# A change to a kernel

A Trainium2 kernel in raw Bass. Each change is traced through the code before it is run; then its result is given, and at the end why.

## The inputs

From the reference program:

~~~python
kernel_name = 'mk_decoder_preln_d1_seqx_r4_0616a1'
~~~

The reference program's inputs, by name, type and shape:

~~~text
x: float32 [32, 128, 512]
ctx_2048: float32 [32, 128, 512]
L0_attn_Wq: float32 [512, 512]
L0_attn_Wk: float32 [512, 512]
L0_attn_Wv: float32 [512, 512]
L0_attn_Wo: float32 [512, 512]
L0_attn_lq1: float32 [16]
L0_attn_lk1: float32 [16]
L0_attn_lq2: float32 [16]
L0_attn_lk2: float32 [16]
L0_xattn_Wq: float32 [128, 128]
L0_xattn_bq: float32 [128]
L0_xattn_Wk: float32 [128, 128]
L0_xattn_bk: float32 [128]
L0_xattn_Wv: float32 [128, 128]
L0_xattn_bv: float32 [128]
L0_xattn_Wo: float32 [128, 128]
L0_xattn_bo: float32 [128]
L0_ffn_gate_w: float32 [512, 32]
L0_ffn_w_gate: float32 [32, 512, 352]
L0_ffn_w_up: float32 [32, 512, 352]
L0_ffn_w_down: float32 [32, 352, 512]
L0_ffn_sw_gate: float32 [512, 704]
L0_ffn_sw_up: float32 [512, 704]
L0_ffn_sw_down: float32 [704, 512]
~~~

## The kernel

This version passes the check below. Parts that the changes do not touch are left out, as marked.

~~~python
import itertools
import math
import numpy as np
import concourse.bass as bass
from concourse import mybir
from contextlib import ExitStack
NB = 32
BLK = 256
NBLK, NPAIR = 128, 96
NONE = NBLK - NPAIR
UNITS = [u for p in range(NPAIR) for u in [p] + ([NPAIR + p // 3] if p % 3 == 2 else [])]
ROOM = 4096
NROW = 32 * ROOM
LAMBDA_INIT = 0.8 - 0.6 * math.exp(-0.3 * 12)
BIG = 3.0e38
C_ID, C_TRI, C_ONE, C_SEL, C_COS, C_SIN, C_MSK, C_AB, C_BI = 0, 128, 256, 384, 512, 1024, 1536, 2048, 2051
C_BA = C_BI + 1
C_END = C_BA + 32
C_IX, C_QP, C_SP, C_W = C_END + 1, C_END + 2, C_END + 3, C_END + 4
C_HP, C_M2, C_OF, C_HF = C_END + 5, C_END + 6, C_END + 7, C_END + 8
C_N = C_END + 9
NZ = 32 + NB // 2 + 3
NXB, NXA = 6, 8
XL = [len(range(q, NB, NXB)) for q in range(NXB)]
LAG, AHEAD = 12, 14
PRE, TAB = 8, 7
NX, NE, NO, NC = 4, 4, 4, 4
RE, X_SV, X_SG, X_TOK = 80, 0, 32, 64
NTOK = NB * 128
FAR = 1.0e6
f32, f32r, bf16, i32 = mybir.dt.float32, mybir.dt.float32r, mybir.dt.bfloat16, mybir.dt.int32
ALU, ACT, AX = mybir.AluOpType, mybir.ActivationFunctionType, mybir.AxisListType
def drain(g):
    for _ in g:
        pass
def rest(n):
    for _ in range(n):
        yield
def none(*_):
    return iter(())
# ... lines 41 to 95 stand in the diff
def ending(do, part):
    rounds = iter(range(16 * NB + 14, 16 * (NB + 4)))
    for _ in part:
        for n in itertools.islice(rounds, 4):
            cross_round(do, n)
def cross_round(do, n):
    b, r = divmod(n, 16)
    if 0 <= n - LAG < 16 * NB:
        do("score", n - LAG)
    do(*{0: ("keys_of", b, 0), 1: ("maxima", b - 1, 1), 2: ("rotate", b + 1, 0, 0), 3: ("rotate", b + 1, 0, 1),
         4: ("shares", b - 2, 1), 5: ("rotate", b + 1, 1, 0), 6: ("rotate", b + 1, 1, 1), 7: ("sums", b - 1, 0),
         8: ("rank", b - 4), 9: ("maxima", b, 0), 10: ("shares", b - 1, 0), 11: ("turn_g", b - 3), 12: ("keys_of", b, 1),
         13: ("gate", b - 3), 14: ("join", b - 2), 15: ("sums", b - 1, 1)}[r])
    if 0 <= n < 16 * NB:
        do("top", n)
    if r == 0:
        do("expand", b - 2, 1)
        do("stats_g", b - 3)
    if r == 1:
        do("narrow", b - 4)
    if r == 4:
        do("choose", b - 4)
        do("norm_g", b - 3)
        do("total", b + 1, 0)
        do("load_y", b + 2)
    if r == 5:
        do("last", b - 1, 0)
    if r == 6:
        do("copy_v", b - 1, 0)
        do("high", b + 1, 0)
        do("low", b + 1, 0)
    if r == 7:
        do("weights", b - 4)
# ... lines 129 to 163 left out
    piece, at = divmod(n - (16 * NB - 80), 8)
    if at == 0 and 0 <= piece < 8:
# ... lines 166 to 286 left out
p_bo p_xT p_q p_k p_v p_s p_aw p_pv p_oT p_wo p_r p_vx p_tp p_nt p_at p_av p_su p_rc p_wx p_x3 p_g p_rk
p_cnt p_acr p_pl p_x p_gu p_h p_y
a_le a_xT a_qA a_vA a_e a_awT a_sq a_oT a_nt a_nm a_ng a_rc a_hi a_vh a_px a_ox a_x3 a_sg a_xt a_si a_ht a_sp
v_na v_nx v_n3 v_xn v_qB v_kT v_nm v_nb v_cc v_aw v_o v_ms v_on v_x1 v_t
v_top v_r16 v_on2 v_x2 v_rt v_m v_si v_tab v_pl v_wr v_xt v_h v_ht v_y v_sp v_sum v_end
a_ws a_ch a_mh a_oh v_ws l_cl l_ml l_ol
l_xl l_oo
l_na l_nx l_n3 l_tt l_ms l_lo l_tk""".split()
def build(nc, I, out):
    top = ExitStack()
    with top:
        def sb(stack, name, shape, dt=f32):
            return stack.enter_context(nc.sbuf_tensor(name, shape, dt))
# ... lines 300 to 303 left out
        S = {n: top.enter_context(nc.semaphore("s_" + n)) for n in SIGNALS}
        XE = nc.dram_tensor("xs_beside", (NROW, RE), f32, kind="Internal").ap()
        ps = top.enter_context(nc.psum_tensor("ps", [128, 8 * 512], f32))
        def bank(i, a=0, b=512):
            return ps[:, i * 512 + a:i * 512 + b]
# ... lines 309 to 312 left out
        KQ = nc.dram_tensor("kq_parts", (2, 2, 2, 128, 512), f32, kind="Internal").ap()
# ... lines 314 to 335 left out
        idb = sb(ax, "idb", [128, 128], bf16)
# ... lines 337 to 402 left out
        OTH = sb(ax, "OTH", [128, 4, 128], f32r)
        WG0, WD0, WG1, WD1 = place(WG0=([128, 2, 2, 4, 352], f32r), WD0=([128, 2, 3, 512], f32r),
                                   WG1=([128, 2, 2, 4, 352], f32r), WD1=([128, 2, 3, 512], f32r))
        WG, WD = (WG0, WG1), (WD0, WD1)
        cx = sb(ax, "cx", [128, 512])
        xm, xmL = raw_and_low(ax, "xm", [128, 512])
        CXS = sb(ax, "CXS", [128, 2, 2, 512], f32r)
        XMH = sb(ax, "XMH", [128, 512], f32r)
        [kT] = place(kT=([128, 4, 4, 128],))
        T1 = sb(ax, "T1", [128, 2, 2, 512])
        [XTS] = place(XTS=([128, 2, 2, 4, 256], f32r))
        HL = sb(ax, "HL", [128, 2, 2, 2, 512], f32r)
        HI, LO = HL[:, :, :, 0, :], HL[:, :, :, 1, :]
        [WAH] = place(WAH=([128, 2, 4, 512], f32r))
        KS = sb(ax, "KS", [128, 2, 4, 512], f32r)
        qA, qB = place(qA=([128, 4, 4, 128],), qB=([128, 4, 4, 128],))
        QS = sb(ax, "QS", [128, 2, 4, 512], f32r)
        ax.close()
        C = Counts()
        block = top.enter_context(nc.Block())
        @block.tensor
        def _(pe):
            def turn(src, bk):
                for c in range(4):
                    m = pe.transpose(bank(bk, 128 * c, 128 * c + 128), src(c), ident)
                return m
            zero = {"free": None}
            def bank0(signal, count):
                if zero["free"]:
                    pe.wait_ge(*zero["free"])
                zero["free"] = (S[signal], count)
            def three(out_, lh, rh, first, last):
# ... lines 435 to 473 stand in the diff
                                  lambda p: XTS[:, p2 % 2, p, c, :], c == 0, c == 3)
                return e
            def q(n):
                pe.wait_ge(S["l_xl"], 2 * (n // 2) + 2)
                if n < 2:
                    pe.wait_ge(S["v_ws"], 2 * n + 1)
                if n == 1:
                    pe.wait_ge(S["a_qA"], 1)
# ... lines 482 to 496 stand in the diff
                pe.wait_ge(S["l_xl"], b + 1)
                if b == NB - 1:
                    pe.wait_ge(S["a_vA"], b)
                if b == 0:
                    pe.wait_ge(S["d_w"], 128)
                    for hh in range(2):
                        e = pe.matmul(bank(7, 0, 1), WO[:, hh, :], BX[:, 4 + hh:5 + hh], start=(hh == 0), stop=(hh == 1))
                    e.then_inc(S["p_bo"], 1)
                    pe.wait_ge(S["v_ws"], 5)
                for c in range(4):
                    e = three(bank(5), lambda p: XTS[:, b // 2 % 2, p, c, 128 * (b % 2):128 * (b % 2) + 128],
                              lambda p: WBL[:, 0, c, :] if p else WH[:, 0, c, :], c == 0, c == 3)
                e.then_inc(S["p_v"], 1)
            def turned(m):
                pe.wait_ge(S["v_aw"], m + 1)
                bank0("a_awT", m + 1)
                turn(lambda c: aw[:, c, :], 0).then_inc(S["p_aw"], 1)
            def values(m):
                b, u = divmod(m, 4)
                pe.wait_ge(S["a_awT"], m + 1)
                if u == 0:
                    pe.wait_ge(S["a_vA"], b + 1)
                if m:
                    pe.wait_ge(S["v_o"], m)
                else:
                    pe.wait_ge(S["v_set"], 9)
                for j in range(4):
                    h = 4 * (2 * (u // 2) + j % 2) + 2 * (u % 2) + j // 2
                    e = pe.matmul(bank(7, 32 * j, 32 * j + 32), awT[:, j, :], vA[:, b % 2, 32 * h:32 * h + 32],
                                  start=True, stop=True)
                e.then_inc(S["p_pv"], 1)
            def turn_o(b):
                pe.wait_ge(S["v_on"], b + 1)
# ... lines 530 to 553 stand in the diff
                if r % 8 == 0:
                    pe.wait_ge(S["d_s%d" % (2 * d + r // 8)], 192 * (b // 2 + 1))
                if n >= 2:
                    pe.wait_ge(S["v_top"], n - 1)
                for i in range(2):
                    e = pe.matmul(bank(1 + 2 * (n % 2) + i), QS[64 * i:64 * i + 48, d, pp, 128 * qc:128 * qc + 128],
                                  KS[64 * i:64 * i + 48, d, pp, :], start=True, stop=True)
                e.then_inc(S["p_tp"], 1)
            def maxima(b, hh):
                g = 2 * b + hh
                pe.wait_ge(S["v_top"], 8 * g + 8)
                bank0("a_nt", g + 1)
                for qc in range(4):
                    e = pe.transpose(ps[0:4, 128 * qc:128 * qc + 128], NM[:, g % 2, qc, :], ident)
                e.then_inc(S["p_nt"], 1)
            def score(n):
                g, r = divmod(n, 8)
                d, pp, sc = g // 2 % 2, 2 * (g % 2) + r % 2, r // 2
                if r == 0:
                    pe.wait_ge(S["d_nt"], 32 * (g + 1))
                if n == 0:
                    pe.wait_ge(S["d_w"], 160 + 16 * NZ)
                if n:
                    pe.wait_ge(S["a_px"], n)
                for i in range(2):
                    e = pe.matmul(bank(5 + i), KS[64 * i:64 * i + 49, d, pp, 128 * sc:128 * sc + 128],
                                  QS[64 * i:64 * i + 49, d, pp, :], start=True, stop=True)
                e.then_inc(S["p_at"], 1)
                if sc and r % 2 == 1:
                    apply(g, sc - 1)
            def apply(g, sc):
                b, hh = divmod(g, 2)
                pe.wait_ge(S["a_px"], 8 * g + 2 * sc + 2)
# ... lines 587 to 592 left out
                for j in range(4):
                    e = pe.matmul(ps[32 * j:32 * j + 32, 7 * 512:8 * 512], vh[:, b % 2, sc, 4 * hh + j, :],
# ... lines 595 to 599 left out
            def rotate(b, kq, pm):
# ... lines 601 to 604 left out
                if b == 0:
                    pe.wait_ge(S["v_ws"], 9)
# ... lines 607 to 650 left out
            def cross_step(name, b, *at):
# ... lines 652 to 654 left out
                if name in steps and 0 <= b < (16 * NB if name in ("score", "top") else NB):
                    steps[name](b, *at)
            pe.wait_ge(S["d_cst"], 16)
            self_part(self_step, cross_step)
            pe.wait_ge(S["a_e"], 4 * NB)
            pe.wait_ge(S["a_vA"], NB)
            pe.wait_ge(S["v_x1"], NB)
# ... lines 662 to 689 left out
            def s3(n):
# ... lines 691 to 694 left out
                for c in range(3):
                    r = 128 if c < 2 else 96
                    m = pe.transpose(ps[0:r, 6 * 512 + 128 * c:6 * 512 + 128 * c + 128],
# ... lines 698 to 715 left out
            def table():
# ... lines 717 to 724 left out
                pe.transpose(ps[0:1, 0:128], er[:, 0:1], ident)
                pe.transpose(ps[0:1, 128:256], er[:, 1:2], ident).then_inc(S["p_acr"], 1)
# ... lines 727 to 736 left out
        def _(act):
            def copy_x(b):
# ... lines 739 to 742 left out
            def low_xt(b):
                act.wait_ge(S["a_xT"], 2 * b + 1)
                if b >= 4:
                    act.wait_ge(S["p_v"], b - 3)
                    act.wait_ge(S["p_k"], 2 * (b // 2) - 2)
                act.activation(XTS[:, b // 2 % 2, 0, :, 128 * (b % 2):128 * (b % 2) + 128], xT[:, :, :], ACT.Copy).then_inc(S["a_xT"], 1)
            def low_ot(b):
                act.wait_ge(S["a_oT"], 2 * b + 1)
                act.activation(OTH[:, :, :], oT[:, :, :], ACT.Copy).then_inc(S["a_oT"], 1)
            def evict_q(n):
                p2, h = divmod(n, 2)
                act.wait_ge(S["v_qB"], n + 1)
                if p2 >= 2:
                    act.wait_ge(S["p_s"], 8 * (p2 - 1))
                act.activation(qA[:, 2 * (p2 % 2):2 * (p2 % 2) + 2, 2 * h:2 * h + 2, :],
                               bank(5).rearrange("p (c b k) -> p b c k", c=2, b=2), ACT.Copy,
                               scale=CST[:, C_AB:C_AB + 1]).then_inc(S["a_qA"], 1)
            def evict_v(b):
# ... lines 761 to 764 left out
            def exps(m):
                d, u = m % 2, m % 4
                act.wait_ge(S["v_nb"], m + 1)
                if m >= 2:
                    act.wait_ge(S["v_aw"], m - 1)
                sums = ps[:, 512 * (1 + 2 * d):512 * (3 + 2 * d)].rearrange("p (h k) -> p h k", k=128)
                for h in range(8):
                    e = act.activation(PA[:, d, h, :], sums[:, h, :], ACT.Exp, bias=nb4[:, d, h:h + 1], scale=0.25,
                                       accum_out=SU[:, 8 * u + h:8 * u + h + 1])
                e.then_inc(S["a_e"], 1)
            def copy_aw(m):
                act.wait_ge(S["p_aw"], m + 1)
                if m:
                    act.wait_ge(S["p_pv"], m)
                act.activation(awT[:, :, :], bank(0), ACT.Copy).then_inc(S["a_awT"], 1)
            def square(b):
                act.wait_ge(S["v_o"], 4 * b + 4)
                if b:
                    act.wait_ge(S["p_oT"], b)
                act.activation(SQ[:, :, :], OA[:, b % 2, :, :], ACT.Square).then_inc(S["a_sq"], 1)
            def copy_o(b):
                act.wait_ge(S["p_oT"], b + 1)
                if b:
                    act.wait_ge(S["p_wo"], b)
                act.activation(oT[:, :, :], bank(0), ACT.Copy).then_inc(S["a_oT"], 1)
            def begin_qk():
                act.wait_ge(S["d_qk"], 32)
                for h in range(2):
                    for w in range(2):
                        act.activation(WAH[:, w, :, 256 * h:256 * h + 256], WA[:, w, :, 256 * h:256 * h + 256],
                                       ACT.Copy).then_inc(S["a_ws"], 1)
            def begin_a():
                act.wait_ge(S["v_set"], 5)
                act.activation(le[:, :], ls[:, :], ACT.Exp).then_inc(S["a_le"], 1)
                for w in range(2):
                    act.activation(WH[:, w, :, :], WB[:, w, :, :], ACT.Copy).then_inc(S["a_ws"], 1)
# ... lines 801 to 817 stand in the diff
                act.wait_ge(S["p_nt"], g + 1)
                if g:
                    act.wait_ge(S["d_nt"], 32 * g)
                else:
                    act.wait_ge(S["d_w"], 160 + 16 * NZ)
                act.activation(NT[:, :], ps[0:4, 0:512], ACT.Copy).then_inc(S["a_nt"], 1)
            def score(n):
                act.wait_ge(S["p_at"], n + 1)
                if n >= 4:
                    act.wait_ge(S["p_av"], (n - 4) // 2 + 1)
                act.activation(PX[:, n % 4, :, :], ps[:, 5 * 512:7 * 512], ACT.Exp, scale=0.25).then_inc(S["a_px"], 1)
            def high_c(b):
                act.wait_ge(S["d_c"], 16 * (b + 1))
                if b >= 2:
                    act.wait_ge(S["p_vx"], 2 * (b - 1))
                    act.wait_ge(S["p_r"], 4 * (b - 2) + 2)
                act.activation(CXS[:, b % 2, 0, :], cx[:, :], ACT.Copy).then_inc(S["a_ch"], 1)
            def high_m(b):
                act.wait_ge(S["a_nm"], b + 1)
                act.activation(XMH[:, :], xm[:, :], ACT.Copy).then_inc(S["a_mh"], 1)
            def high_o(b, hh):
                act.wait_ge(S["v_on2"], 2 * b + hh + 1)
                if b == 0 and hh == 0:
                    act.wait_ge(S["p_wo"], NB)
                if b >= 2:
                    act.wait_ge(S["p_wx"], b - 1)
                act.activation(OS[:, b % 2, 0, hh, :], on2[:, hh, :], ACT.Copy).then_inc(S["a_oh"], 1)
            def norm_m(b):
                act.wait_ge(S["l_nx"], 3 * b + 3)
                if b:
                    act.wait_ge(S["p_r"], 4 * b)
                act.activation(xm[:, :], XB[:, place_of(b)[0], :], ACT.Identity, bias=sX[:, 0:1], scale=sX[:, 1:2]
                               ).then_inc(S["a_nm"], 1)
# ... lines 851 to 857 left out
            def high(b, kq):
                act.wait_ge(S["l_tt"], 2 * b + kq + 1)
                if b == kq == 0:
                    act.wait_ge(S["p_v"], NB)
                    act.wait_ge(S["p_k"], NB)
# ... lines 863 to 901 left out
            def cross_step(name, b, *at):
# ... lines 903 to 905 left out
                if name in steps and 0 <= b < (16 * NB if name in ("score", "top") else NB):
                    steps[name](b, *at)
# ... lines 908 to 947 left out
            def s2(n):
# ... lines 949 to 952 left out
                else:
                    act.wait_ge(S["v_x1"], NB)
                act.activation(HS[:, q, :], bank(2 + q, 0, 352), ACT.Silu).then_inc(S["a_si"], 1)
            def s3(n):
# ... lines 957 to 960 left out
                for r, a, b in ((128, 0, 256), (96, 256, 384)):
                    e = act.activation(HT[0:r, q, 0, a:b], ps[0:r, 6 * 512 + a:6 * 512 + b], ACT.Copy)
# ... lines 963 to 974 left out
        def _(dve):
# ... lines 976 to 980 left out
            def normed(src, dst, stats, last, final, b):
                dve.wait_ge(S[last], 3 * b + 3)
                dve.tensor_scalar(dst, src, stats[:, 0:1], stats[:, 1:2], ALU.subtract, ALU.mult).then_inc(S[final], 1)
            def stats(b):
# ... lines 985 to 988 left out
            def norm_x(b):
# ... lines 990 to 992 left out
            def tops(m):
                d = m % 2
                dve.wait_ge(S["p_s"], m + 1)
                if m:
                    dve.wait_ge(S["v_nb"], m)
                sums = ps[:, 512 * (1 + 2 * d):512 * (3 + 2 * d)].rearrange("p (h k) -> p h k", k=128)
                dve.tensor_reduce(nm[:, :], sums, AX.X, ALU.max, negate=True).then_inc(S["v_nm"], 1)
                dve.wait_ge(S["v_nm"], m + 1)
                if m >= 2:
                    dve.wait_ge(S["a_e"], m - 1)
                dve.tensor_scalar(nb4[:, d, :], nm[:, :], 0.25, None, ALU.mult).then_inc(S["v_nb"], 1)
            def evict_q(n):
                p2, h = divmod(n, 2)
                dve.wait_ge(S["p_q"], n + 1)
                if p2 >= 2:
                    dve.wait_ge(S["p_s"], 8 * (p2 - 1))
                dve.tensor_scalar(qB[:, 2 * (p2 % 2):2 * (p2 % 2) + 2, 2 * h:2 * h + 2, :],
                                  bank(5).rearrange("p (c b k) -> p b c k", c=2, b=2), CST[:, C_AB + 1:C_AB + 2], None,
                                  ALU.mult).then_inc(S["v_qB"], 1)
            def evict_k(n):
                p2, h = divmod(n, 2)
                dve.wait_ge(S["p_k"], n + 1)
                if p2 >= 2:
                    dve.wait_ge(S["p_s"], 8 * (p2 - 1))
                dve.tensor_copy(kT[:, 2 * (p2 % 2):2 * (p2 % 2) + 2, 2 * h:2 * h + 2, :],
                                bank(6).rearrange("p (c b k) -> p b c k", c=2, b=2)).then_inc(S["v_kT"], 1)
            def weigh(m):
                d, u = m % 2, m % 4
                s1, s2 = SU[:, 8 * u:8 * u + 8:2], SU[:, 8 * u + 1:8 * u + 8:2]
                dve.wait_ge(S["a_e"], m + 1)
# ... lines 1023 to 1037 left out
            def scaled(m):
                b, u = divmod(m, 4)
# ... lines 1040 to 1054 left out
            def norm_o(b):
# ... lines 1056 to 1058 left out
            def add_x(b):
                x = XA[:, b % NXA, :]
                dve.wait_ge(S["p_wo"], b + 1)
                dve.tensor_tensor(x, bank(6), x, ALU.add).then_inc(S["v_x1"], 1)
            def begin_a():
                dve.wait_ge(S["d_w"], 128)
                dve.tensor_tensor(lm[:, :, :], LQ[:, 0:4:2, :], LQ[:, 1:4:2, :], ALU.mult).then_inc(S["v_set"], 1)
                dve.wait_ge(S["v_set"], 4)
                dve.tensor_reduce(ls[:, :], lm[:, :, :], AX.X, ALU.add).then_inc(S["v_set"], 1)
                dve.wait_ge(S["a_le"], 1)
                dve.tensor_tensor(neglam[:, :], le[:, 1:2], le[:, 0:1], ALU.subtract).then_inc(S["v_set"], 1)
                dve.wait_ge(S["v_set"], 6)
                dve.tensor_scalar(neglam[:, :], neglam[:, :], -LAMBDA_INIT, None, ALU.add).then_inc(S["v_set"], 1)
                dve.memset(G[:, :], BIG)
                dve.memset(LM[:, :], BIG)
                dve.memset(RM[:, :, :], 0.0).then_inc(S["v_set"], 1)
                low_b(0)
            def low_b(w):
                dve.wait_ge(S["a_ws"], w + 5)
                dve.tensor_tensor(WBL[:, w, :, :], WB[:, w, :, :], WH[:, w, :, :].bitcast(f32),
                                  ALU.subtract).then_inc(S["v_ws"], 1)
            def begin_o():
                dve.wait_ge(S["p_bo"], 1)
                dve.tensor_tensor(bo[:, :], bank(7, 0, 1), BX[:, 6:7], ALU.add).then_inc(S["v_set"], 1)
                low_b(1)
            def begin_qk():
                for h in range(2):
                    for w in range(2):
                        at = slice(256 * h, 256 * h + 256)
                        dve.wait_ge(S["a_ws"], 2 * h + w + 1)
                        dve.tensor_tensor(WAL[:, w, :, at], WA[:, w, :, at], WAH[:, w, :, at].bitcast(f32),
                                          ALU.subtract).then_inc(S["v_ws"], 1)
            def split_w():
# ... lines 1092 to 1098 stand in the diff
                elif name in ("stats", "norm_x", "evict_q", "evict_k", "mean_square", "norm_o", "add_x") and 0 <= n < NB:
                    if name == "norm_o" and n == 2:
                        split_w()
                    {"stats": stats, "norm_x": norm_x, "evict_q": evict_q, "evict_k": evict_k,
                     "mean_square": mean_square, "norm_o": norm_o, "add_x": add_x}[name](n)
                    if name == "norm_x" and n == 1:
                        begin_qk()
                    if name == "norm_x" and n == 2:
                        begin_a()
                    if name == "evict_k" and n == 1:
                        begin_o()
            def top(n):
                b, r = divmod(n, 16)
                g, p, qc = n // 8, r // 4 % 2, r % 4
                dve.wait_ge(S["p_tp"], n + 1)
                if r % 8 == 0 and g >= 2:
                    dve.wait_ge(S["p_nt"], g - 1)
                bk = 1 + 2 * (n % 2)
                dve.tensor_reduce(NM[:, g % 2, qc, p:4:2], ps[:, 512 * bk:512 * bk + 1024].rearrange("p (i k) -> p i k", k=512),
                                  AX.X, ALU.max, negate=True).then_inc(S["v_top"], 1)
            def stats_m(b):
                q, before = place_of(b)
                dve.wait_ge(S["d_x%d" % q], 16 * (XL[q] + before + 1))
                if b:
                    dve.wait_ge(S["l_nx"], 3 * b)
                statistics(XB[:, q, :], 1, "v_nx", b)
            def stats_g(b):
                dve.wait_ge(S["v_x2"], b + 1)
                if b:
                    dve.wait_ge(S["l_n3"], 3 * b)
                statistics(XB[:, place_of(b)[0], :], 2, "v_n3", b)
            def rotate(b, kq, pm):
# ... lines 1131 to 1136 left out
                if b == kq == pm == 0:
                    dve.wait_ge(S["p_s"], 4 * NB)
# ... lines 1139 to 1218 left out
            def cross_step(name, b, *at):
# ... lines 1220 to 1222 left out
                if name in steps and 0 <= b < (16 * NB if name in ("score", "top") else NB):
                    steps[name](b, *at)
            dve.wait_ge(S["d_cst"], 16)
            dve.tensor_copy(idb[:, :], ident).then_inc(S["v_set"], 1)
# ... lines 1227 to 1278 left out
            def s3(n):
                q = n % 2
                dve.wait_ge(S["a_ht"], n + 1)
                for r, a, b in ((128, 0, 256), (96, 256, 384)):
                    e = dve.tensor_tensor(HT[0:r, q, 1, a:b], ps[0:r, 6 * 512 + a:6 * 512 + b],
# ... lines 1284 to 1315 left out
            def table():
# ... lines 1317 to 1325 left out
                for half in (first, last):
                    dve.tensor_copy(cn[:, half], bank(0, 0, 32)).then_inc(S["v_tab"], 1)
# ... lines 1328 to 1404 left out
                dve.tensor_copy(EB[:, :], ps[0:1, 0:128]).then_inc(S["v_tab"], 1)
                dve.tensor_copy(RB[:, :], ps[0:1, 128:256]).then_inc(S["v_tab"], 1)
                for q, col in enumerate((1, 3)):
                    dve.tensor_scalar(dg[:, q, :], ident, er[:, col:col + 1], None, ALU.mult).then_inc(S["v_pl"], 1)
                yield
                dve.wait_ge(S["p_pl"], 1)
                for i in range(2):
                    if i:
                        dve.wait_ge(S["v_pl"], 5)
                    dve.tensor_scalar(pl[:, 0, :], bank(0, 0, 128), CST[:, C_BI:C_BI + 1], float(128 * i), ALU.add,
                                      ALU.add).then_inc(S["v_pl"], 1)
                    dve.wait_ge(S["v_pl"], 3 * i + 3)
                    dve.tensor_tensor(pl[:, 1, :], pl[:, 0, :], bank(0, 128, 256), ALU.is_ge).then_inc(S["v_pl"], 1)
                    dve.wait_ge(S["v_pl"], 3 * i + 4)
                    dve.scalar_tensor_tensor(out=SLOT[:, i:256:2], in0=pl[:, 0, :], scalar=1.0, in1=pl[:, 1, :],
                                             op0=ALU.add, op1=ALU.mult).then_inc(S["v_pl"], 1)
            cross_part(cross_step)
            ending(cross_step, second_part(none, split, none, rows, s1, s2, s3, s4, table))
        @block.gpsimd
        def _(pool):
            def power(b, which, stats, wait, sem):
                pool.wait_ge(S[wait], 2 * b + 2)
                pool.tensor_scalar(ve[:, which, :], mv[:, which, 1:2], 1e-5, None, ALU.add).then_inc(S[sem], 1)
                pool.wait_ge(S[sem], 3 * b + 1)
                pool.tensor_tensor(stats[:, 1:2], ve[:, which, :], mh[:, 0:1], ALU.pow).then_inc(S[sem], 1)
                pool.wait_ge(S[sem], 3 * b + 2)
                if which == 0:
                    pool.tensor_copy(stats[:, 0:1], mv[:, which, 0:1]).then_inc(S[sem], 1)
                else:
                    pool.tensor_scalar(stats[:, 0:1], mv[:, which, 0:1], stats[:, 1:2], -1.0, ALU.mult,
                                       ALU.mult).then_inc(S[sem], 1)
            def rms(b):
                pool.wait_ge(S["v_ms"], b + 1)
                pool.tensor_scalar(MS[:, :], MS[:, :], 1.0 / 32, 1e-5, ALU.mult, ALU.add).then_inc(S["l_ms"], 1)
                pool.wait_ge(S["l_ms"], 3 * b + 1)
# ... lines 1440 to 1446 stand in the diff
                    rms(n)
                if name == "low_xt" and 0 <= n < NB:
                    pool.wait_ge(S["a_xT"], 2 * n + 2)
                    low, high = (XTS[:, n // 2 % 2, p, :, 128 * (n % 2):128 * (n % 2) + 128] for p in (1, 0))
                    pool.tensor_tensor(low, xT[:, :, :], high.bitcast(f32), ALU.subtract).then_inc(S["l_xl"], 1)
                if name == "low_ot" and 0 <= n < NB:
                    pool.wait_ge(S["a_oT"], 2 * n + 2)
                    pool.tensor_tensor(oTL[:, :, :], oT[:, :, :], OTH[:, :, :].bitcast(f32), ALU.subtract
                                       ).then_inc(S["l_oo"], 1)
            def stats_m(b):
                if b:
                    pool.wait_ge(S["a_nm"], b)
                power(b, 1, sX, "v_nx", "l_nx")
            def stats_g(b):
                if b:
                    pool.wait_ge(S["a_ng"], b)
                power(b, 2, sY, "v_n3", "l_n3")
            def total(b, kq):
                pool.wait_ge(S["v_t"], 4 * b + 2 * kq + 2)
                pool.tensor_tensor(T1[:, kq, 0, :], T1[:, kq, 0, :], T1[:, kq, 1, :], ALU.add).then_inc(S["l_tt"], 1)
            def low(b, kq):
                d = b % 2
                pool.wait_ge(S["a_hi"], 2 * b + kq + 1)
                if b >= 2:
                    pool.wait_ge(S["d_hl%d" % kq], 16 * (b - 1))
                pool.tensor_tensor(LO[:, d, kq, :], T1[:, kq, 0, :], HI[:, d, kq, :].bitcast(f32),
                                   ALU.subtract).then_inc(S["l_lo"], 1)
            def low_c(b):
                pool.wait_ge(S["a_ch"], b + 1)
                pool.tensor_tensor(CXS[:, b % 2, 1, :], cx[:, :], CXS[:, b % 2, 0, :].bitcast(f32),
                                   ALU.subtract).then_inc(S["l_cl"], 1)
            def low_m(b):
# ... lines 1479 to 1498 left out
            def cross_step(name, b, *at):
                steps = {"stats_m": stats_m, "stats_g": stats_g, "total": total, "low": low, "spread": spread,
                         "low_c": low_c, "low_m": low_m, "low_o": low_o, "rows": first_rows}
                if name in steps and 0 <= b < (16 * NB if name in ("score", "top") else NB):
                    steps[name](b, *at)
# ... lines 1504 to 1510 left out
            pool.wait_ge(S["v_x1"], NB)
# ... lines 1512 to 1561 left out
                    out=AC[r % 2][:, :], out_offset=bass.IndirectOffsetOnAxis(ap=TI[:, r % 8:r % 8 + 1], axis=0),
                    in_=YO[:, o % NO, :], in_offset=None, compute_op=ALU.add).then_inc(S["d_o%d" % (o % NO)], 16)
            def load_sum(c):
                if c >= len(C.sums):
                    return
                if c >= NC:
                    pool.wait_ge(S["d_out%d" % (c % NC)], 16 * (c // NC))
                a = C.sums[c]
                for q in range(2):
                    pool.dma_start(CB[:, c % NC, q, :], AC[q][128 * a:128 * a + 128, :]
                                   ).then_inc(S["d_cb%d" % (c % NC)], 16)
            def s4(n):
                kind, a, i, k = ITEMS[n]
                if kind == "m":
                    added(n)
                    if C.row[n] == C.rows - 1:
                        for o in range(len(C.outs) - 2, len(C.outs)):
                            name, count = C.stored(o)
                            pool.wait_ge(S[name], count)
                        for c in range(NC - 1):
                            load_sum(c)
                elif i == 1 and a >= PRE:
                    load_sum(C.sum[a] + NC - 1)
                    if a - PRE < PRE:
                        load_sum(C.sum[a] + NC)
            cross_part(cross_step)
            ending(cross_step, second_part(none, lambda k: rest(12), none, rows, none, none, none, s4, none))
        @block.sync
        def _(sp):
            def load_x(b):
                if b >= NXA:
                    sp.wait_ge(S["d_st%d" % ((b - NXA) % NXB)], 16 * ((b - NXA) // NXB + 1))
                sp.dma_start(XA[:, b % NXA, :], I["x"][b, :, :]).then_inc(S["d_x%d" % (b % NXB)], 16)
# ... lines 1595 to 1601 stand in the diff
                    store_x(n)
                if name == "load_x" and n == 4:
                    zeros()
            def zeros():
                sp.wait_ge(S["l_set"], 2)
                sp.wait_ge(S["d_w"], 128)
                sp.dma_start(XN[NTOK:NTOK + 128, :], zt[:, 0:512]).then_inc(S["d_w"], 16)
                for e in range(32):
                    sp.dma_start(XE[ROOM * e:ROOM * e + BLK, :].rearrange("(p i) d -> p (i d)", i=2), zt[:, 0:2 * RE]
                                 ).then_inc(S["d_w"], 16)
                for i in range(NB // 2):
                    sp.dma_start(AC[1][256 * i:256 * i + 256, :].rearrange("(p i) d -> p (i d)", i=2), zt[:, 0:1024]
                                 ).then_inc(S["d_w"], 16)
                for q in range(2):
                    sp.dma_start(AC[q][NTOK:NTOK + 128, :], zt[:, 0:512]).then_inc(S["d_w"], 16)
            def load_y(b):
                q, before = place_of(b)
                if b == 0:
                    sp.wait_ge(S["d_w"], 128 + 16 * NZ)
                if b >= NB - NXA:
                    sp.wait_ge(S["d_st%d" % (b % NXB)], 16 * (b // NXB + 1))
                if before:
                    sp.wait_ge(S["a_ng"], b - NXB + 1)
                    sp.wait_ge(S["d_xs%d" % (b % 2)], 16 * ((b - NXB) // 2 + 1))
                sp.dma_start(XB[:, q, :], X1[b, :, :]).then_inc(S["d_x%d" % q], 16)
            def load_c(b):
                if b:
                    sp.wait_ge(S["l_cl"], b)
                sp.dma_start(cx[:, :], I["ctx"][b, :, :]).then_inc(S["d_c"], 16)
            def maxima(b, hh):
                sp.wait_ge(S["a_nt"], 2 * b + hh + 1)
                for i in range(2):
# ... lines 1634 to 1647 left out
            def stack(b, kq, hh):
                d = b % 2
                to, done = (KS, QS)[kq], S["d_s%d" % (2 * d + hh)]
                parts = KQ[d, kq, :, :, :].rearrange("r (p i c) t -> i r c p t", i=2, c=16)
                sp.wait_ge(S["d_hl%d" % kq], 16 * (b + 1))
                if b == hh == 0:
                    sp.wait_ge(S["p_s"], 4 * NB)
                    sp.wait_ge(S["p_k"], NB)
# ... lines 1656 to 1659 left out
                for i in range(2):
                    for r, row in ((0, 16 * kq), (1, 16 * kq + 16), (0, 32 * (1 - kq))):
                        sp.dma_start(to[64 * i + row:64 * i + row + 16, d, 2 * hh:2 * hh + 2, :].bitcast(f32),
                                     parts[i, r][:, 2 * hh:2 * hh + 2, :]).then_inc(done, 16)
# ... lines 1664 to 1672 left out
            def cross_step(name, b, *at):
                steps = {"gate": gate, "maxima": maxima, "away": away, "stack": stack, "join": join, "norm_g": norm_g,
                         "load_y": load_y, "load_c": load_c, "land": lambda k, piece: land_shared(k, piece)}
                if name in steps and 0 <= b < (16 * NB if name in ("score", "top") else NB):
                    steps[name](b, *at)
            sp.dma_start(CST[:, :], I["cst"]).then_inc(S["d_cst"], 16)
            load_x(0)
            load_x(1)
            load_x(2)
# ... lines 1682 to 1687 left out
            sp.dma_start(WO[:, :, :], I["wo"]).then_inc(S["d_w"], 16)
# ... lines 1689 to 1692 left out
            def land_shared(k, piece):
                q, s = k % 2, int(SETS[k][1])
                done = S["d_wt%d" % q]
                if k < 2 and piece == 0:
                    sp.wait_ge(S["v_x1"], NB)
# ... lines 1698 to 1702 left out
                elif piece == 2:
# ... lines 1704 to 1787 left out
def laid_out(inputs):
# ... lines 1789 to 1794 left out
    wo = np.zeros((128, 2, 128), np.float32)
    turned = (np.arange(8)[:, None] * 16 + swap[None, :]).ravel()
    for kq, (W, b) in enumerate(((Wk, g["L0_xattn_bk"]), (Wq, g["L0_xattn_bq"]))):
        for pm, r in enumerate((np.arange(128), turned)):
            wx[:, 2 * kq + pm, :] = W[r, :].T
            bx[:, 2 * kq + pm] = b[r]
    for hh in range(2):
        for j in range(4):
            rows = 16 * (4 * hh + j) + np.arange(16)
            wv[:, 128 * hh + 32 * j:128 * hh + 32 * j + 16] = g["L0_xattn_Wv"][rows, :].T
            wo[32 * j:32 * j + 16, hh, :] = g["L0_xattn_Wo"][:, rows].T
            bx[32 * j:32 * j + 16, 4 + hh] = g["L0_xattn_bv"][rows]
    bx[:, 6] = g["L0_xattn_bo"]
    a = {
        "x": g["x"], "ctx": g["ctx_2048"], "cst": constants(), "wx": wx, "wv": wv, "wo": wo, "bx": bx,
# ... lines 1810 to 1828 left out
~~~

## The check

Each version is built for the chip and then run in the instruction-level simulator with its race detector on. The run must end, and the outputs must be finite and agree with the reference within bounds. A version can fail by a data race, a semaphore race, a deadlock, NaN or inf, wrong values, a read of memory that it has not written, or a refusal by the build. The simulator fills memory that was never written with NaN and refuses most reads of bytes that still belong to an earlier tile.

## Change 1, to the kernel above

~~~diff
--- before.py
+++ after.py
@@ -41,55 +41,69 @@
 def place_of(b):
     return b % NXB, b // NXB
 def self_part(do, do_cross):
-    for m in range(-16, 4 * NB + 6):
-        b, u = divmod(m, 4)
-        do("scores", m)
-        do("tops", m)
-        if u == 0:
+    for w in range(-9, 2 * NB + 3):
+        b, odd = divmod(w, 2)
+        e, o = 2 * w, 2 * w + 1
+        late = b - 2 == NB - 1
+        do("scores", w)
+        if odd:
+            do("load_x", b + 5)
+            do("turn_x", b + 4)
+            do("copy_x", b + 4)
+            do("low_xt", b + 4)
+        else:
             do("turn_o", b - 2)
             do("copy_o", b - 2)
+            do("low_ot", b - 2)
+        do("tops", e)
+        do("tops", o)
+        do("values", o - 2)
+        do("scaled", o - 2)
+        if odd:
+            do("v", b + 1)
+            do("wo", b - 2, 0)
+        else:
             do("q", b + 2)
-        if u == 1:
-            do("k", b + 2)
-            if b - 2 == NB - 1:
-                do("wo", b - 2)
-        if u == 2:
-            do("load_x", b + 5)
-            do("v", b + 1)
-        if u == 3:
-            do("turn_x", b + 4)
-            do("copy_x", b + 4)
+            do("k", b + 2, 0)
+            if late:
+                do("wo", b - 2, 0)
+        do("exps", e)
+        do("exps", o)
+        do("weigh", e)
+        if not odd:
+            do("evict_q", b + 2)
+        do("turned", e)
+        do("weigh", o)
+        do("copy_aw", e)
+        if odd:
+            do("wo", b - 2, 1)
             do("evict_v", b + 1)
-            if b - 2 < NB - 1:
-                do("wo", b - 2)
-        do("exps", m)
-        if u == 0:
-            do("low_ot", b - 2)
-        if u == 3:
-            do("low_xt", b + 4)
-        do("weigh", m - 1)
-        do("values", m - 2)
-        do("turned", m - 1)
-        do("copy_aw", m - 1)
-        do("scaled", m - 2)
-        for a, when in ((b - 3, 0), (b - 2, 1)):
-            if u == when and (when == 0 or a == NB - 1):
-                do("add_x", a)
-                do("store_x", a)
-        if u == 1:
-            do("evict_q", b + 2)
+            do("norm_o", b - 1)
+        else:
+            do("k", b + 2, 1)
+            if late:
+                do("wo", b - 2, 1)
+            do("other_q", b + 2)
+            do("evict_k", b + 2)
+            do("norm_x", b + 4)
             do("square", b - 1)
-            do("stats", b + 4)
-        if u == 2:
-            do("evict_k", b + 2)
             do("mean_square", b - 1)
             do("rms", b - 1)
-            do("norm_x", b + 4)
-        if u == 3:
-            do("norm_o", b - 1)
-        if m >= 4 * NB + 6 - AHEAD:
+        do("values", e)
+        do("scaled", e)
+        if e >= 4 * NB + 6 - AHEAD:
             for n in range(2):
-                cross_round(do_cross, 2 * (m - (4 * NB + 6)) + n)
+                cross_round(do_cross, 2 * (e - (4 * NB + 6)) + n)
+        do("turned", o)
+        do("copy_aw", o)
+        if odd or late:
+            do("add_x", b - 2)
+            do("store_x", b - 2)
+        if odd:
+            do("stats", b + 5)
+        if o >= 4 * NB + 6 - AHEAD:
+            for n in range(2):
+                cross_round(do_cross, 2 * (o - (4 * NB + 6)) + n)
 def cross_part(do):
     for n in range(16 * NB + 14):
         cross_round(do, n)
@@ -435,39 +449,40 @@
                 pe.matmul(out_, lh(0), rh(0), start=first, stop=False)
                 pe.matmul(out_, lh(0), rh(1), start=False, stop=False)
                 return pe.matmul(out_, lh(1), rh(0), start=False, stop=last)
-            def scores(m):
-                b, u = divmod(m, 4)
-                d, bk = b % 4, 1 + 2 * (m % 2)
-                if u == 0:
+            def scores(w):
+                b, odd = divmod(w, 2)
+                d, m = b % 4, 2 * w
+                if not odd:
                     pe.wait_ge(S["a_qA"], 2 * (b // 2) + 2)
                     pe.wait_ge(S["v_qB"], 2 * (b // 2) + 2)
                     pe.wait_ge(S["v_kT"], 2 * (b // 2) + 2)
                 if m == 0:
                     pe.wait_ge(S["v_set"], 2)
                 if m >= 2:
-                    pe.wait_ge(S["a_e"], m - 1)
+                    pe.wait_ge(S["a_e"], m)
                 for j in range(4):
-                    for r in range(2):
+                    for r in range(4):
                         at = slice(32 * r, 32 * r + 32)
-                        pe.matmul(ps[32 * j:32 * j + 32, 512 * (bk + r):512 * (bk + r) + 512], idb[at, at],
+                        pe.matmul(ps[32 * j:32 * j + 32, 512 * (1 + r):512 * (1 + r) + 512], idb[at, at],
                                   mkb[at, j, :].unsqueeze(1).broadcast_to([32, 4, 128]), start=True, stop=False,
                                   skip_group_check=True, tile_position=(32 * r, 32 * j))
                 for i in range(2):
                     for hf in range(2):
-                        for r in range(2):
-                            q, j, ct = (qB if hf else qA), 2 * (u % 2) + r, 2 * (u // 2) + i
+                        for j in range(4):
+                            q, ct = (qB if hf else qA), 2 * odd + i
                             col = i * 256 + hf * 128
-                            e = pe.matmul(bank(bk + r, col, col + 128), q[32 * j:32 * j + 32, d, ct, :],
+                            e = pe.matmul(bank(1 + j, col, col + 128), q[32 * j:32 * j + 32, d, ct, :],
                                           kT[32 * j:32 * j + 32, d, ct, :], start=False,
                                           stop=i == 1 and hf == 1, skip_group_check=True)
-                e.then_inc(S["p_s"], 1)
+                            if i == 1 and hf == 1 and j % 2 == 1:
+                                e.then_inc(S["p_s"], 1)
             def turn_x(b):
                 pe.wait_ge(S["v_xn"], b + 1)
                 bank0("a_xT", 2 * b + 1)
                 turn(lambda c: xn[:, 128 * c:128 * c + 128], 0).then_inc(S["p_xT"], 1)
-            def project(bk, w, n):
+            def project(bk, w, n, parts):
                 p2, h = divmod(n, 2)
-                for i in range(2):
+                for i in parts:
                     for c in range(4):
                         e = three(bank(bk, 256 * i, 256 * i + 256),
                                   lambda p: (WAL if p else WAH)[:, w, c, 256 * h + 128 * i:256 * h + 128 * i + 128],
@@ -482,15 +497,18 @@
                     pe.wait_ge(S["v_qB"], 1)
                 if n >= 2:
                     pe.wait_ge(S["a_vA"], n - 1)
-                project(5, 0, n).then_inc(S["p_q"], 1)
-            def k(n):
+                project(5, 0, n, (0, 1)).then_inc(S["p_q"], 1)
+            def k(n, half):
+                if half:
+                    project(6, 1, n, (1,)).then_inc(S["p_k"], 1)
+                    return
                 if n < 2:
                     pe.wait_ge(S["v_ws"], 2 * n + 2)
                 if 0 < n < 5:
                     pe.wait_ge(S["v_kT"], n)
                 if n >= 5:
                     pe.wait_ge(S["v_x1"], n - 4)
-                project(6, 1, n).then_inc(S["p_k"], 1)
+                project(6, 1, n, (0,))
             def v(b):
                 pe.wait_ge(S["a_qA"], min(b + 2, NB))
                 pe.wait_ge(S["v_qB"], min(b + 2, NB))
@@ -530,24 +548,26 @@
                 bank0("a_oT", 2 * b + 1)
                 on = SQ[:, :, :].rearrange("p h d -> p (h d)")
                 turn(lambda c: on[:, 128 * c:128 * c + 128], 0).then_inc(S["p_oT"], 1)
-            def wo(b):
-                pe.wait_ge(S["l_oo"], b + 1)
-                if b + 4 < NB:
-                    pe.wait_ge(S["v_kT"], b + 5)
-                else:
-                    pe.wait_ge(S["v_x1"], b)
-                if b == 0:
-                    pe.wait_ge(S["v_ws"], 6)
-                for c in range(4):
+            def wo(b, half):
+                if half == 0:
+                    pe.wait_ge(S["l_oo"], b + 1)
+                    if b + 4 < NB:
+                        pe.wait_ge(S["v_kT"], b + 5)
+                    else:
+                        pe.wait_ge(S["v_x1"], b)
+                    if b == 0:
+                        pe.wait_ge(S["v_ws"], 6)
+                for c in (2 * half, 2 * half + 1):
                     e = three(bank(6), lambda p: oTL[:, c, :] if p else OTH[:, c, :], lambda p: WBL[:, 1, c, :] if p else WH[:, 1, c, :],
                               c == 0, c == 3)
-                e.then_inc(S["p_wo"], 1)
-            def self_step(name, n):
+                if half:
+                    e.then_inc(S["p_wo"], 1)
+            def self_step(name, n, *at):
                 if name in ("scores", "turned", "values"):
-                    if 0 <= n < 4 * NB:
+                    if 0 <= n < (2 * NB if name == "scores" else 4 * NB):
                         {"scores": scores, "turned": turned, "values": values}[name](n)
                 elif name in ("turn_x", "q", "k", "v", "turn_o", "wo") and 0 <= n < NB:
-                    {"turn_x": turn_x, "q": q, "k": k, "v": v, "turn_o": turn_o, "wo": wo}[name](n)
+                    {"turn_x": turn_x, "q": q, "k": k, "v": v, "turn_o": turn_o, "wo": wo}[name](n, *at)
             def top(n):
                 b, r = divmod(n, 16)
                 d, pp, qc = b % 2, r // 4, r % 4
@@ -801,17 +821,17 @@
             def split_w():
                 for to, src in ((WXH, WX), (WVH, WV), (WOH, WO)):
                     act.activation(to[:], src[:], ACT.Copy).then_inc(S["a_ws"], 1)
-            def self_step(name, n):
+            def self_step(name, n, *at):
                 if name in ("exps", "copy_aw"):
                     if 0 <= n < 4 * NB:
                         {"exps": exps, "copy_aw": copy_aw}[name](n)
-                elif name in ("copy_x", "evict_q", "evict_v", "square", "copy_o", "low_xt", "low_ot") and 0 <= n < NB:
+                elif name in ("copy_x", "other_q", "evict_v", "square", "copy_o", "low_xt", "low_ot") and 0 <= n < NB:
                     if name == "square" and n == 2:
                         split_w()
-                    {"copy_x": copy_x, "low_xt": low_xt, "low_ot": low_ot, "evict_q": evict_q, "evict_v": evict_v, "square": square, "copy_o": copy_o}[name](n)
+                    {"copy_x": copy_x, "low_xt": low_xt, "low_ot": low_ot, "other_q": evict_q, "evict_v": evict_v, "square": square, "copy_o": copy_o}[name](n)
                     if name == "low_xt" and n == 1:
                         begin_qk()
-                    if name == "evict_q" and n == 0:
+                    if name == "other_q" and n == 0:
                         begin_a()
             def maxima(b, hh):
                 g = 2 * b + hh
@@ -1092,7 +1112,7 @@
                 for k, (low, raw, high) in enumerate(((WXL, WX, WXH), (WVL, WV, WVH), (WOL, WO, WOH))):
                     dve.wait_ge(S["a_ws"], k + 7)
                     dve.tensor_tensor(low[:], raw[:], high[:].bitcast(f32), ALU.subtract).then_inc(S["v_ws"], 1)
-            def self_step(name, n):
+            def self_step(name, n, *at):
                 if name in ("tops", "weigh", "scaled"):
                     if 0 <= n < 4 * NB:
                         {"tops": tops, "weigh": weigh, "scaled": scaled}[name](n)
@@ -1440,7 +1460,7 @@
                 pool.tensor_tensor(MR[:, :], MS[:, :], mh[:, :], ALU.pow).then_inc(S["l_ms"], 1)
                 pool.wait_ge(S["l_ms"], 3 * b + 2)
                 pool.tensor_scalar(MR[:, :], MR[:, :], 1.0 - LAMBDA_INIT, None, ALU.mult).then_inc(S["l_ms"], 1)
-            def self_step(name, n):
+            def self_step(name, n, *at):
                 if name == "stats" and 0 <= n < NB:
                     power(n, 0, sA, "v_na", "l_na")
                 if name == "rms" and 0 <= n < NB:
@@ -1595,7 +1615,7 @@
             def store_x(b):
                 sp.wait_ge(S["v_x1"], b + 1)
                 sp.dma_start(X1[b, :, :], XA[:, b % NXA, :]).then_inc(S["d_st%d" % (b % NXB)], 16)
-            def self_step(name, n):
+            def self_step(name, n, *at):
                 if name == "load_x" and 3 <= n < NB:
                     load_x(n)
                 if name == "store_x" and 0 <= n < NB:
~~~

### Trace

1. Hunks in order.
- `self_part`: one trip per pair of heads groups (`w`), with reordered steps. It sets the order in which every engine meets its waits.
- `scores(w)`: two `m` at once, PSUM banks 1-4, two `p_s` increments, wait `a_e >= m`.
- `project`/`q`/`k`: `k` is split in halves over bank 6, with `p_k` on the second half.
- `wo(b, half)`: contraction steps 0,1 then 2,3, bank 6, `p_wo` on the second half.
- PE `self_step`: passes `*at` and bounds `scores` by `2 * NB`.
- ACT `self_step`: the name `other_q` replaces `evict_q`, and its hook runs `begin_a`.
- DVE, Pool and SP `self_step`: accept `*at`.

2. `scores`. For w=0, m=0, `j` 0..3 go to banks 1..4. The last pass (i=1, hf=1) increments `p_s` at j=1 and j=3. `tops(0)` reads from 512*1 to 512*3, banks 1 and 2; `tops(1)` reads banks 3 and 4. Does the first increment come early? The matmuls left after it write banks 3 and 4, and the Trainium skill's TensorE page says matmuls complete in program order, so banks 1 and 2 are finished.
For w=5, m=10: `a_e >= 10` means `exps(9)` is done, so all four banks have been read. For w=63, m=126, `p_s` ends at 128, which equals `4 * NB`. Closed.

3. Row tiles in `scores`. The mask matmul of row tile `32 * r` goes to bank 1+r, and the product of row tile `32 * j` goes to bank 1+j. Distinct row tiles never share a bank, so the row-tile collision closes. The mask now reads `mkb` partitions 64-127; the lines that fill `mkb` are left out, so its contents there cannot be settled.

4. Slots of `qA`, `qB`, `kT`. Eviction waits `p_s >= 8 * (p2 - 1)`. For p2=2, n=4, b=2, w=4: `p_s >= 8` needs `scores(3)`, issued one trip earlier. Closed.

5. Bank 6. `k(5,0)` at w=6 waits `v_x1 >= 1`, so `add_x(0)` has read `wo(0)`. `add_x(0)` is at b=2, w=5. `wo(0,0)` at w=5 waits `v_kT >= 5`, meaning `evict_k(4)` at w=4. Does another group open between the halves? Odd trips hold only `wo` and even trips only `k`. In the late trip b=33, `k(35)` is out of range. `k` half 1 clears bits after half 0 has finished its columns, and the data stays. Closed.

6. X buffers. `load_x(b + 5)` at w=2b+1 waits for the store of b+5-8 = b-3, as `NXA` is 8. `store_x(b-3)` was issued at w=2b-1, earlier on the same queue. Closed. Trip b=3: `load_x(8)` waits for `store_x(0)`, issued at w=5.

7. XTS. `low_xt(b+4)` at w=2b+1 waits `p_v >= b+1`, so `v(b)`, issued at w=2b-1. For b=0, `p_k >= 2` means `k(1,1)` at w=-2. No order of those two waits alone forms a cycle.

8. First trips, setup hooks. `stats(0)` is at w=-9, `norm_x(0)` at w=-8, `turn_x(0)` at w=-7. `norm_x(1)` at w=-6 is followed by DVE `begin_qk`, which waits for ACT `begin_qk` after `low_xt(1)` at w=-5. That needs `turn_x(1)` and `norm_x(1)`, and the latter came before the hook. Closed.
At w=-4, DVE does `evict_q(0)`, `evict_k(0)`, `norm_x(2)`, then `begin_a`, which waits `a_le`. ACT's `begin_a` follows `other_q(0)`, which needs `v_qB >= 1`, already given. Closed.

9. Third hook: `if name == "evict_k" and n == 1: begin_o()`. `evict_k(b + 2)` with n=1 gives b=-1, w=-2. DVE's order in that trip is `evict_q(1)`, `evict_k(1)`, `begin_o()`, then `norm_x(3)`, because `do("evict_k", b + 2)` stands before `do("norm_x", b + 4)`. `begin_o` starts with `dve.wait_ge(S["p_bo"], 1)`. Who increments `p_bo`? In the printed code only PE's `v(0)`, under `if b == 0`: `e.then_inc(S["p_bo"], 1)`. `v(b + 1)` with argument 0 is at b=-1, odd, w=-1.

10. What does PE meet before `v(0)`? After `k(1,1)` of w=-2, trip w=-1 gives `scores(-1)` (out of range), then `do("turn_x", b + 4)` = `turn_x(3)`, then `values(-3)` (out of range), then `v(0)`. `turn_x(3)` begins `pe.wait_ge(S["v_xn"], b + 1)`, that is `v_xn >= 4`. The body of `norm_x` is left out, but the per-block wait and `normed(..., final, b)` show one increment per block. `norm_x(0)`, `(1)`, `(2)` at w=-8, -6, -4 give 3. The fourth is `norm_x(3)`, behind `begin_o` on DVE.

11. Does anything break the ring? PE stands at `v_xn >= 4` and cannot issue `v(0)`. DVE stands at `p_bo >= 1` and cannot issue `norm_x(3)`. Each engine runs its own stream in order, so neither passes its wait.
In the former order, `v(0)` was at b=-1, u=2 and `turn_x(3)` at u=3. PE therefore gave `p_bo` before needing the fourth `v_xn`, while DVE's `evict_k(1)`, `norm_x(3)` order was the same. The move of `turn_x` ahead of `v` closes the ring.

12. Are PE and DVE sure to reach these points? PE's `q(1)` needs `l_xl >= 2`, `v_ws >= 3`, `a_qA >= 1` and `v_qB >= 1`, all supplied by steps before w=-2. `k(1,0)` needs `v_ws >= 4` and `v_kT >= 1`, also supplied. `evict_k(1)` then runs on `p_k >= 2`. Nothing earlier changes the ring.

13. Remaining: `wo` late halves at w=66 write bank 6 once, for block 31, and `add_x(31)` follows in that trip through `odd or late`. The loop ends at w=66, so all blocks are stored. Closed.

14. Weighing: the unseen `mkb` contents are only an open point, and would matter later, at w=0. The ring between `begin_o` and `turn_x(3)` is met at w=-1 on every schedule, before any score is formed. The forecast is a hang: Vector waits for `p_bo`, TensorE for the fourth `v_xn`, and the other engines then stall behind them.

Verdict before the run: it deadlocks (chance of passing: 4 in 100).

### Result

The version deadlocked.

~~~text
DeadlockException: Deadlock detected!
simulate(): machine quiescent with 19 timeline(s) still parked — deadlock:
  core 0 I-176: parked on SemWait { wait: SyncWait { sync_type: semaphore, id: 209, ant_name: Some("s_v_xn"), wait_mode: sem_ge_imm, wait_value: Some(4), wait_reg: None }, receive_overhead_ns: 12 }
  core 0 I-29103: parked on SemWait { wait: SyncWait { sync_type: semaphore, id: 156, ant_name: Some("s_p_xT"), wait_mode: sem_ge_imm, wait_value: Some(4), wait_reg: None }, receive_overhead_ns: 4 }
  core 0 I-38702: parked on SemWait { wait: SyncWait { sync_type: semaphore, id: 155, ant_name: Some("s_p_bo"), wait_mode: sem_ge_imm, wait_value: Some(1), wait_reg: None }, receive_overhead_ns: 7 }
  core 0 I-50790: parked on SemWait { wait: SyncWait { sync_type: semaphore, id: 185, ant_name: Some("s_a_xT"), wait_mode: sem_ge_imm, wait_value: Some(8), wait_reg: None }, receive_overhead_ns: 35 }
[cut]
~~~

## Trying a fix

Steps 9 to 11 found this ring. `s_v_xn` at 4 is TensorE in `turn_x(3)`; `s_p_bo` at 1 is Vector in `begin_o`. `s_p_xT` at 4 and `s_a_xT` at 8 follow from `turn_x(3)`. A repair can issue `v(0)` before that turn.

~~~diff
--- before.py
+++ after.py
@@ -49,4 +49,5 @@
         if odd:
             do("load_x", b + 5)
+            do("v", b + 1)
             do("turn_x", b + 4)
             do("copy_x", b + 4)
@@ -61,5 +62,4 @@
         do("scaled", o - 2)
         if odd:
-            do("v", b + 1)
             do("wo", b - 2, 0)
         else:
~~~

At w=-1 `v(0)` needs `a_qA` and `v_qB` at 2, `v_ws` at 5 and `l_xl` at 1, all supplied by earlier trips or before `begin_o`. It gives `p_bo`, so `norm_x(3)` can release `turn_x(3)`. Only TensorE handles the name `v`, and banks 5 and 0 stay apart, so counts and slots keep their values. The remaining risk is `mkb` on partitions 64-127, whose filling is left out, and the left-out waits of the cross rounds. Chance of passing: 76 in 100.

The patched version passed the check.

The run confirms that, with `v(0)` issued before `turn_x(3)`, the version ends and its outputs agree; the patched version was not run on a chip. The patch cures the ring and adds no wait. It keeps the new order except that every `v` now stands before the turn of its trip. Another place to mend is the even trip, where `norm_x` could stand ahead of `evict_k`; no printed run tested that.

## Why change 1 failed

The rule that decides the case is from the code: two in-order streams deadlock when each waits for an increment that stands behind the other's wait. Before the change `v(0)` came at u == 2 and `turn_x(3)` at u == 3 of the same block, which protected the hook. The Trainium skill's hang page names unsatisfiable waits as a cause of hangs, so a chip would hang too (not run).

The trace in hindsight. Steps 9 to 11 decided it, and they hold. Step 10 rested on the left-out body of `norm_x` for one increment per block; the park at 4 agrees with it. The doubt in step 3 about `mkb` partitions 64-127 is answered for the simulator by the patched version, which leaves `scores` as the change wrote it and passes.

To carry over. When a step list shared by several engines is reordered, replay the warm-up trips for the one-time setup hooks: for each hook's wait, check that the signalling engine meets no earlier wait that needs work issued behind the hook.
